# A change to a kernel

A Trainium2 kernel in raw Bass. Each change is traced through the code before it is run; then its result is given, and at the end why.

## The inputs

The reference program's inputs, by name, type and shape:

~~~text
x: float32 [1024, 512]
src: int32 [32768]
dst: int32 [32768]
L0_gnn_weight: float32 [512, 512]
L0_gnn_bias: float32 [512]
L0_ffn_Wg: float32 [512, 8]
L0_ffn_bg: float32 [8]
L0_ffn_W1: float32 [8, 512, 256]
L0_ffn_b1: float32 [8, 256]
L0_ffn_W2: float32 [8, 256, 512]
L0_ffn_b2: float32 [8, 512]
L0_ffn_Ws1: float32 [512, 256]
L0_ffn_bs1: float32 [256]
L0_ffn_Ws2: float32 [256, 512]
L0_ffn_bs2: float32 [512]
L1_gnn_weight: float32 [8, 512, 512]
L1_gnn_bias: float32 [512]
L1_ffn_weight: float32 [512, 512]
~~~

## The kernel

This version passes the check below. Parts that the changes do not touch are left out, as marked.

~~~python
from contextlib import ExitStack
import concourse.bass as bass
from concourse import mybir
F32 = mybir.dt.float32
F32R = mybir.dt.float32r
BF16 = mybir.dt.bfloat16
I32 = mybir.dt.int32
U32 = mybir.dt.uint32
ALU = mybir.AluOpType
ACT = mybir.ActivationFunctionType
AX_X = mybir.AxisListType.X
ABSMAX = bass.bass_isa.ReduceOp.absmax
MAX = bass.bass_isa.ReduceOp.max
P = 128
N = 1024
D = 512
NB = N // P
# ... lines 18 to 22 left out
NW = N // WD
# ... lines 24 to 28 left out
DPT = N // TILES
# ... lines 30 to 33 left out
NE = 9
F = 256
FB = F // P
# ... lines 37 to 40 left out
HALVES = N // 512
# ... lines 42 to 44 left out
NR = NE - 1
TOP = 2
CHUNKS = TOP * NB
BLKS = (TOP * N + NR * (P - 1)) // P
# ... lines 49 to 54 stand in the diff
LOAD_TURN = (1, 1, 2, 2, 1, 3, 1, 3)
# ... lines 56 to 61 stand in the diff
ROWSUM, DEG0, DINV0, DEG1, DINV1, M2_DINV1, NEG_DINV1, DEG_POS = range(8)
MAGIC = 1.5 * 2.0 ** 20
# ... lines 64 to 74 left out
def build(nc, x_in, src_in, dst_in, w0_in, bias0_in, wg_in, bg_in, w1_in, b1_in, bs1_in, w2_in, b2_in,
          wc_in, bias1_in, wf_in, out):
    ctx = ExitStack()
    with ctx:
        base = (nc.sbuf_base + 31) // 32 * 32
        def at(name, shape, dt, offset):
            return nc.alloc_sbuf_tensor_at(name, shape, dt, offset=base + int(offset * KB))
        def sem(name):
            return ctx.enter_context(nc.semaphore(name))
        AT = at("AT", [P, NB, N], F32R, 0)
# ... lines 85 to 87 left out
        U = 80
        xh = at("xh", [P, 2, D], F32, 200)
        ident = at("ident", [P, P], F32, 204)
# ... lines 91 to 97 left out
        chosen = at("chosen", [P, CHUNKS + 1, NR], BF16, 205.5625)
        degs = at("degs", [P, 8, NB], F32, 205.875)
# ... lines 100 to 123 left out
        pair = at("pair", [P, 5, NB], F32, 207.5)
# ... lines 125 to 127 left out
        S = at("S", [P, NB, N], F32R, U + 64)
# ... lines 129 to 150 left out
        off = at("off", [P, 4], F32, 31.6875)
# ... lines 152 to 170 left out
        wcol = at("wcol", [NW, 4], F32, U + 74)
        tabf = at("tabf", [1, NW + 1], F32, U + 74.25)
        tab = at("tab", [1, 2 * NW + 1], I32, U + 75)
        W = at("W", [P, place(NR - 1) + 1, 4 * KD * F], F32R, 0)
        exp_raw = [at(f"exp_raw{e}", [P, 2 * KD * F], F32, 16 * place(e) + 8) for e in range(NR)]
        ws1_raw = at("ws1_raw", [P, KD, F], F32, U + 60)
        ws2_raw = at("ws2_raw", [P, FB, D], F32, U + 116)
        h_raw = at("h_raw", [P, FB, N], F32, U + 104)
        ws1_hi = at("ws1_hi", [P, KD, F], F32R, U + 56)
        ws1_lo = at("ws1_lo", [P, KD, F], F32R, U + 60)
        h_hi = at("h_hi", [P, FB, N], F32R, U + 96)
        h_lo = at("h_lo", [P, FB, N], F32R, U + 104)
# ... lines 183 to 188 stand in the diff
        places = at("places", [1, BLKS], I32, 203.75)
        picks = at("picks", [BR, BLKS + 1], F32R, 203.875)
        xb_hi = at("xb_hi", [P, 2, D], F32R, 32)
        xb_lo = at("xb_lo", [P, 2, D], F32R, 36)
        hb = at("hb", [P, 2, F], F32, 40)
        hb_hi = at("hb_hi", [P, 2, F], F32R, 42)
        hb_lo = at("hb_lo", [P, 2, F], F32R, 44)
# ... lines 196 to 199 left out
        mixed = at("mixed", [P, TOP, NB, D], F32, U + 48)
# ... lines 201 to 207 left out
        topi = at("topi", [P, TOP, NB], F32, T + 7.75)
        pos = at("pos", [P, CHUNKS, NR], F32, T + 8)
        own_pos = at("own_pos", [P, CHUNKS, NR], F32, T + 8.5)
        cnt_i = at("cnt_i", [P, 2, NR], I32, T + 9)
# ... lines 212 to 228 left out
        deg_row = at("deg_row", [1, N], F32, U + 92)
        xhT = at("xhT", [P, KD, N], F32, U + 32)
        xq = at("xq", [P, KD, N], BF16, U + 84)
        wq = at("wq", [P, KD, D], BF16, U + 0)
        qtmp_w = [[at(f"qtmp_w{c}{n}", [P, 1, D], F32, U + 4 + 6 * c + 2 * n) for n in range(3)] for c in range(2)]
        x_magic = at("x_magic", [P, KD, N], BF16, U + 48)
# ... lines 235 to 237 left out
        bank = [ctx.enter_context(nc.psum_tensor(f"bank{i}", [P, 512], F32)) for i in range(8)]
        x_spill = nc.dram_tensor("x_spill", [P, NB, D], F32, kind="Internal").ap()
        at_dram = nc.dram_tensor("at_dram", [P, NB, N], F32, kind="Internal").ap()
        x_dram = nc.dram_tensor("x_dram", [N, D], F32, kind="Internal").ap()
        y_dram = nc.dram_tensor("y_dram", [TOP * N + BLKS * P, D], F32, kind="Internal").ap()
# ... lines 243 to 249 left out
        wg_split = sem("wg_split")
        wg_hi_done = sem("wg_hi_done")
# ... lines 252 to 264 stand in the diff
        oh_used = sem("oh_used")
        win_done = sem("win_done")
# ... lines 267 to 297 left out
        b12_ld = sem("b12_ld")
        b12_hi_done = sem("b12_hi_done")
        b12_ready = sem("b12_ready")
        deg_rows = sem("deg_rows")
# ... lines 302 to 307 stand in the diff
        ws_ld = sem("ws_ld")
        ws_hi_done = sem("ws_hi_done")
# ... lines 310 to 326 left out
        shared_done = sem("shared_done")
        x_summed = sem("x_summed")
        at_back = sem("at_back")
        spilled = sem("spilled")
        degmax_ready = sem("degmax_ready")
# ... lines 332 to 338 stand in the diff
        wc_ld = sem("wc_ld")
        wchi_done = sem("wchi_done")
# ... lines 341 to 379 left out
        def _(sp):
# ... lines 381 to 390 left out
            def load_expert(e):
                raw = exp_raw[e]
                for k, w in enumerate((w1_in, w2_in)):
                    sp.dma_start(raw[:, k * KD * F:(k + 1) * KD * F].rearrange("p (k n) -> p k n", k=(KD, FB)[k]),
# ... lines 395 to 402 left out
            sp.dma_start(ws2_raw[:, :, :], w2_in[NR].rearrange("(k p) n -> p k n", p=P)).then_inc(ws_ld, 16)
# ... lines 404 to 408 left out
            sp.dma_start(ws1_raw[:, :, :], w1_in[NR].rearrange("(k p) n -> p k n", p=P)).then_inc(ws_ld, 16)
            sp.wait_ge(b12_zero, 1)
# ... lines 411 to 416 stand in the diff
            for m in range(NB - 1):
                store_rows(m)
# ... lines 419 to 442 left out
            for i in range(YS):
                sp.wait_ge(scattered[i], 16 * ((BLKS - i + YS - 1) // YS))
# ... lines 445 to 451 stand in the diff
            with sp.Fori(2, KC) as s:
                load_cheb(s)
# ... lines 454 to 470 left out
        def _(pool):
            steps = [0]
            def link(ins):
                steps[0] += 1
                ins.then_inc(pool_step, 1)
                pool.wait_ge(pool_step, steps[0])
# ... lines 477 to 492 left out
            nc.gpsimd.tensor_copy(identb[:, :], ident[:, :]).then_inc(consts, 1)
# ... lines 494 to 496 left out
            nc.gpsimd.memset(chosen[:, :, :], 0.0).then_inc(consts, 1)
            nc.gpsimd.memset(starts[:, :, :], 0.0).then_inc(consts, 1)
            nc.gpsimd.memset(onesb[:, :], 1.0).then_inc(consts, 1)
            nc.gpsimd.memset(expert[:, :], float(NR)).then_inc(consts, 1)
# ... lines 501 to 518 left out
            def ln_rows(i, m):
# ... lines 520 to 522 left out
                nc.gpsimd.tensor_scalar(shift[:, i, m:m + 1], meanvar[:, i, m, 0:1], rstd[:, i, m:m + 1], -1.0,
                                        ALU.mult, ALU.mult).then_inc(ln_rstd, 1)
            def split_lo(out_lo, raw, hi, done):
                nc.gpsimd.tensor_tensor(out_lo, raw, hi.bitcast(F32), ALU.subtract).then_inc(done, 1)
            def x_biased(m):
                pool.wait_ge(ln_norm, m + 1)
                nc.gpsimd.tensor_tensor(x[:, m, :], x[:, m, :], bias0[:, :], ALU.add).then_inc(xb_ready, 1)
# ... lines 530 to 537 left out
            for m in range(NB):
# ... lines 539 to 541 left out
                nc.gpsimd.tensor_tensor(degs[:, DINV0, m:m + 1], degs[:, DEG0, m:m + 1], nhalf[:, 0:1], ALU.pow).then_inc(dinv0_ready, 1)
                nc.gpsimd.tensor_tensor(d, d.bitcast(F32), ident[:, :], ALU.add).then_inc(s_ready, 1)
# ... lines 544 to 546 left out
            nc.gpsimd.memset(b12_raw[:, :], 0.0).then_inc(b12_zero, 1)
# ... lines 548 to 574 left out
                pool.wait_ge(wchi_done, s + 1)
                split_lo(wc_lo[i][:, :, :], wc_raw[:, :, :], wc_hi[i][:, :, :], wclo_done)
# ... lines 577 to 583 stand in the diff
                    cheb_lo(2 * t + i + 2, i)
            pool.wait_ge(x_back, 16)
            pool.wait_ge(bias1_ld, 16)
            def xr_biased(m):
                nc.gpsimd.tensor_tensor(xr[:, m, :], xr[:, m, :], bias1[:, :], ALU.add).then_inc(xr_ready, 1)
# ... lines 589 to 597 left out
            for m in range(ADDED_BY_DMA):
                pool.wait_ge(fp8_scaled, m + 1)
                nc.gpsimd.dma_start(out[m * P:(m + 1) * P, :], scaled_out[:, m, :], accum_op=ALU.add).then_inc(out_added, 16)
        @block.scalar
        def _(act):
            def copy(out_ap, in_ap, done, scale=1.0):
                nc.scalar.activation(out_ap, in_ap, ACT.Copy, scale=scale).then_inc(done, 1)
# ... lines 605 to 619 left out
            act.wait_ge(idx_rows, 1)
            copy(slo[:, :], slo_i[:, :], idx_rows)
            act.wait_ge(idx_turned, 1)
# ... lines 623 to 668 left out
            def expert_hi(e):
                act.wait_ge(exp_ld[LOAD_LANE[e]], 32 * LOAD_TURN[e])
                copy(W[:, place(e), 0:2 * KD * F], exp_raw[e][:, :], exp_hi_done)
            def shared_hi(hi, raw, n):
                act.wait_ge(ws_ld, 16 * n)
                copy(hi, raw, ws_hi_done)
            def hidden(j):
# ... lines 676 to 679 left out
                copy(h_hi[:, f, cols], h_raw[:, f, cols], hhi_done)
            expert_hi(0)
            expert_hi(1)
            for m in range(NB + 1):
# ... lines 684 to 690 left out
                    turn_hi(1, m - 1)
                if m == 1:
# ... lines 693 to 699 stand in the diff
            hidden(3)
            act.wait_ge(topdiff, 1)
            nc.scalar.activation(pair[:, 1, :], pair[:, 0, :], ACT.Exp).then_inc(topexp, 1)
# ... lines 703 to 709 left out
            def cheb_hi(s, i):
# ... lines 711 to 713 left out
                copy(wc_hi[i][:, :, :], (wc_raw0 if isinstance(s, int) and s == 0 else wc_raw)[:, :, :], wchi_done)
            def block_hi(b):
                act.wait_ge(xb_turned, b + 1)
                copy(xb_hi[:, b % 2, :], bank[6 + b % 2][:, :], xb_hi_done)
            block_hi(0)
            block_hi(1)
            for b in range(BLKS):
                act.wait_ge(hb_done, b + 1)
                nc.scalar.activation(hb[:, b % 2, :], bank[(0, 3)[b % 2]][:, 0:F], ACT.Relu).then_inc(hb_kept, 1)
# ... lines 723 to 725 left out
                copy(hb_hi[:, b % 2, :], bank[4 + b % 2][:, 0:F], hb_hi_done)
                if b + 4 < NR:
                    if b == 0:
                        act.wait_ge(b12_ready, 1)
# ... lines 730 to 735 stand in the diff
            act.wait_ge(shared_done, NB)
            for half in range(HALVES):
                act.wait_ge(deg_rows, half + 1)
                copy(deg_row[:, half * 512:half * 512 + 512], bank[DEG_BANKS[half]][0:1, :], deg_rows_kept)
            for m in range(NB + 4):
# ... lines 741 to 745 left out
                    turn_hi(2, m - 1)
                if m >= 4:
# ... lines 748 to 754 stand in the diff
            act.wait_ge(spilled, 16 * NB)
            with act.Fori(0, 3) as t:
# ... lines 757 to 762 left out
            def scaled_x(c):
# ... lines 764 to 767 left out
                copy(xhT[:, :, cols], xhT[:, :, cols], x_scaled, scale=x_scale)
# ... lines 769 to 799 left out
        def _(dve):
# ... lines 801 to 803 left out
            def link(ins):
                chain[1] += 1
                ins.then_inc(dve_step[chain[0]], 1)
                dve.wait_ge(dve_step[chain[0]], chain[1])
# ... lines 808 to 810 left out
            def turn_lo(i, m):
                dve.wait_ge(ln_hi, NB * i + m + 1)
                cols = slice(m * P, (m + 1) * P)
                nc.vector.tensor_tensor(xT_lo[:, :, cols], bank[turn_bank(i, m)][:, :].rearrange("p (k n) -> p k n", k=KD),
                                        xT_hi[:, :, cols].bitcast(F32), ALU.subtract).then_inc(ln_lo, 1)
# ... lines 816 to 819 left out
            nc.vector.tensor_scalar(slo_i[:, :], src_i[:, :], SL - 1, None, ALU.bitwise_and).then_inc(idx_rows, 1)
            link(nc.vector.tensor_reduce(tilemm_i[:, 1, :], halves, AX_X, ALU.max))
            nc.vector.scalar_tensor_tensor(joint[:, :], dst_i[:, :], float(SH), shi_i[:, :], ALU.mult, ALU.add).then_inc(idx_rows, 1)
            dve.wait_ge(consts, 1)
            link(nc.vector.scalar_tensor_tensor(tilemm[:, :, :], tilemm_i[:, :, :], 1.0, tileno[:, :, :],
                                                ALU.mult, ALU.subtract))
            nc.vector.tensor_reduce(off[:, 0:1], tilemm[:, 1, :], AX_X, ALU.max)
# ... lines 827 to 839 stand in the diff
            dve.wait_ge(consts, 4)
            def one_hot(out, idx, g, width):
                shape = [P, TG // 2, width, 2]
                tiles = idx[:, g * TG:(g + 1) * TG].rearrange("p (t o h) -> p t o h", o=1, h=2).broadcast_to(shape)
                j = jconst[:, 0:width, :].rearrange("p (o n) h -> p o n h", o=1).broadcast_to(shape)
# ... lines 845 to 851 left out
            def w0_low():
                dve.wait_ge(w0_split, 1)
                nc.vector.tensor_tensor(w0_lo[:, :, :], w0_raw[:, :, :], w0_hi[:, :, :].bitcast(F32), ALU.subtract).then_inc(w0_split, 1)
# ... lines 855 to 871 left out
            def general_path():
# ... lines 873 to 878 left out
                for c in range(2):
                    nc.vector.tensor_scalar(diag[:, c, :], ident[:, :], pairmm[:, c:c + 1], None, ALU.mult).then_inc(diag_ready, 1)
                dve.wait_ge(index_rows, 1)
                link(nc.vector.tensor_scalar(wmask[:, 0, :], bank[3][0:NW, 0:PAIRS], wstart[:, 1:2], None, ALU.is_lt))
                link(nc.vector.scalar_tensor_tensor(wmask[:, 1, :], bank[3][0:NW, PAIRS:2 * PAIRS], wstart[:, 0:1],
                                                    wmask[:, 0, :], ALU.is_ge, ALU.mult))
                nc.vector.scalar_tensor_tensor(wsel[:, 0, :], wmask[:, 1, :], -float(PAIRS), iotap[:, 0, :], ALU.mult, ALU.add)
                link(nc.vector.tensor_tensor(wsel[:, 1, :], wmask[:, 1, :], iotap[:, 1, :], ALU.mult))
                nc.vector.tensor_reduce(wcol[:, 0:1], wsel[:, 0, :], AX_X, ALU.min)
# ... lines 888 to 894 stand in the diff
                nc.vector.tensor_tensor(tab[:, NW + 1:2 * NW + 1], bank[3][0:1, P:P + NW], tabf[:, 0:NW], ALU.subtract).then_inc(tab_ready, 1)
                dve.wait_ge(tab_ready, 2)
                for kt in range(NB):
                    for w in range(2 * WG * kt, 2 * WG * (kt + 1)):
# ... lines 899 to 901 left out
                        with dve.Fori(first, after) as v:
                            dve.wait_ge(oh_used, v + 1)
                            slot = v & (RING - 1)
                            for h in range(2):
                                tile = (v + shift) * 2 + h
                                nc.vector.tensor_scalar(oh_row[:, bass.ds(slot, 1), h, :], iotab[:, :].rearrange("p (a n) -> p a n", a=1),
                                                        wbase[:, w:w + 1], jT[:, bass.ds(tile, 1)], ALU.add, ALU.is_equal)
# ... lines 909 to 927 left out
            for m in range(NB + 1):
# ... lines 929 to 931 left out
                if m < NB:
# ... lines 933 to 935 left out
                    nc.vector.scalar_tensor_tensor(S[:, m, :], B[:, m, :], 1.0, bank[BT_BANKS[m % 4]][:, :].bitcast(BF16), ALU.mult, ALU.max,
                                                   accum_out=degs[:, ROWSUM, m:m + 1]).then_inc(s_rows, 1)
                if m == 0:
                    turn_lo(0, NB - 1)
                if m:
                    dve.wait_ge(y_hi_ready, m)
                    nc.vector.scalar_tensor_tensor(y_lo[:, m - 1, :], y[:, m - 1, :], degs[:, DINV0, m - 1:m], y_hi[:, m - 1, :].bitcast(F32),
                                                   ALU.mult, ALU.subtract).then_inc(y_lo_ready, 1)
            def expert_lo(e, k):
                dve.wait_ge(exp_hi_done, e + 1)
                part = slice(k * KD * F, (k + 1) * KD * F)
                raw, lo, hi = exp_raw[e][:, part], W[:, place(e), 2 * KD * F:][:, part], W[:, place(e), 0:2 * KD * F][:, part]
                op = nc.vector.tensor_tensor(lo, raw, hi.bitcast(F32), ALU.subtract)
                if k == 1:
                    op.then_inc(exp_lo_done, 1)
            def shared_weights_lo(lo, raw, hi, n):
                dve.wait_ge(ws_hi_done, n)
                nc.vector.tensor_tensor(lo[:, :, :], raw[:, :, :], hi[:, :, :].bitcast(F32), ALU.subtract).then_inc(ws_lo_done, 1)
            def shared_lo(j):
# ... lines 955 to 962 stand in the diff
                return ap.rearrange("p (a o) -> p a o", o=1).broadcast_to([ap.shape[0], ap.shape[1], n])
            def tall(ap, n):
                return ap.rearrange("p (o a) -> p o a", o=1).broadcast_to([ap.shape[0], n, ap.shape[1]])
            def gates(first, after):
# ... lines 967 to 969 left out
                link(nc.vector.tensor_tensor(gate[:, rows, :], logits[:, rows, 0:8], tall(bgb[:, :], after - first), ALU.add))
                link(nc.vector.tensor_tensor(gate[:, rows, :], logits[:, rows, 8:16], gate[:, rows, :], ALU.add))
# ... lines 972 to 977 left out
            for m in range(NB + 2):
                if m < NB:
                    dve.wait_ge(gcn_done, m + 1)
                    nc.vector.scalar_tensor_tensor(x[:, m, :], bank[GCN_BANKS[m % 4]][:, :], degs[:, DINV0, m:m + 1], x[:, m, :],
                                                   ALU.mult, ALU.add).then_inc(gcn_kept, 1)
# ... lines 983 to 996 left out
                if m == 6:
# ... lines 998 to 1000 left out
                    nc.vector.tensor_scalar(picks[:, BLKS:], expert[:, BLKS:], number_mod[0:BR, 0:1], None, ALU.is_equal).then_inc(b12_ready, 1)
# ... lines 1002 to 1010 left out
            nc.vector.tensor_tensor(chosen[:, 0:CHUNKS, :], wide(experts, NR), tall(iota8[:, :], CHUNKS), ALU.is_equal).then_inc(chosen_ready, 1)
            nc.vector.tensor_tensor(pair[:, 0, :], top8[:, :, 1], top8[:, :, 0], ALU.subtract).then_inc(topdiff, 1)
# ... lines 1013 to 1031 left out
            nc.vector.tensor_tensor(oh_slot[:, :, :, :], slot_b[:, 0, :].rearrange("p (t o h) -> p t o h", o=1, h=2).broadcast_to(pairs),
                                    spread[:, :, :].rearrange("p (o n) h -> p o n h", o=1).broadcast_to(pairs), ALU.is_equal).then_inc(onehots_ready, 1)
# ... lines 1034 to 1039 left out
            nc.vector.tensor_scalar(from_row[:, :], to_row[:, :], N - 1, None, ALU.bitwise_and).then_inc(ids_ready, 1)
# ... lines 1041 to 1045 left out
            nc.vector.tensor_tensor(places[:, :], expert[0:1, 0:BLKS], moved[:, :], ALU.add).then_inc(places_ready, 1)
# ... lines 1047 to 1049 left out
            shared_out(1)
            shared_out(2)
            expert_lo(1, 0)
            shared_out(3)
            def block_lo(b):
                dve.wait_ge(xb_hi_done, b + 1)
                nc.vector.tensor_tensor(xb_lo[:, b % 2, :], bank[6 + b % 2][:, :], xb_hi[:, b % 2, :].bitcast(F32), ALU.subtract).then_inc(xb_lo_done, 1)
# ... lines 1057 to 1061 left out
            def cheb_lo(s, k):
# ... lines 1063 to 1065 left out
                op = nc.vector.tensor_tensor(wc_lo[s][:, ks, :], raw[:, ks, :], wc_hi[s][:, ks, :].bitcast(F32), ALU.subtract)
                if k == 1:
                    op.then_inc(wclo_done, 1)
            block_lo(0)
            expert_lo(1, 1)
# ... lines 1071 to 1076 stand in the diff
                if b:
                    block_out(b - 1)
                dve.wait_ge(hb_hi_done, b + 1)
                nc.vector.tensor_tensor(hb_lo[:, b % 2, :], bank[4 + b % 2][:, 0:F], hb_hi[:, b % 2, :].bitcast(F32), ALU.subtract).then_inc(hb_lo_done, 1)
                if b + 3 < NR:
                    for k in range(2):
                        expert_lo(b + 3, k)
                if b == NR:
                    dve.wait_ge(topexp, 1)
                    link(nc.vector.tensor_scalar(pair[:, 2, :], pair[:, 1, :], 1.0, None, ALU.add))
                    link(nc.vector.reciprocal(pair[:, 3, :], pair[:, 2, :]))
                    link(nc.vector.tensor_tensor(pair[:, 4, :], pair[:, 1, :], pair[:, 3, :], ALU.mult))
                if NR < b <= NR + 2:
# ... lines 1090 to 1116 stand in the diff
                if m == 3:
                    dve.wait_ge(deg1_pow, 1)
# ... lines 1119 to 1125 stand in the diff
                    scaled_lo(0, m - 7, 0)
                if m in (NB, NB + 1):
                    cheb_lo(1, m - NB)
            def take_xw(s, m, i):
                dve.wait_ge(xw_done, NB * s + m + 1)
                nc.vector.tensor_tensor(bs[i][:, m, :], bank[m % 4][:, :], bs[i][:, m, :], ALU.subtract).then_inc(xw_taken, 1)
            def propagate(s, m, i, factor, banks=4):
                dve.wait_ge(prop_done, NB * (s - 1) + m + 1)
                dve.wait_ge(xw_taken, NB * s + m + 1)
                return nc.vector.scalar_tensor_tensor(bs[i][:, m, :], bank[4 + m % banks][:, :], degs[:, factor, m:m + 1], bs[i][:, m, :],
                                                      ALU.mult, ALU.add).then_inc(b_done, 1)
# ... lines 1137 to 1181 left out
            def x_plus(c):
# ... lines 1183 to 1186 left out
                nc.vector.scalar_tensor_tensor(sums, x_magic[:, :, cols], 1.5 * 2.0 ** 14, xhT[:, :, cols], ALU.max, ALU.add).then_inc(x_step, 1)
            def x_minus(c):
                cols, sums = x_part(c)
                dve.wait_ge(x_step, c + 1)
                nc.vector.scalar_tensor_tensor(xq[:, :, cols], x_magic[:, :, cols], 1.5 * 2.0 ** 14, sums, ALU.max, ALU.subtract).then_inc(xq_ready, 1)
            S7 = KC - 1
            def add_x(m):
                dve.wait_ge(xw_taken, NB * S7 + m + 1)
                dve.wait_ge(xr_ready, m + 1)
                nc.vector.tensor_tensor(bs[1][:, m, :], bs[1][:, m, :], xr[:, m, :], ALU.add).then_inc(x_added, 1)
# ... lines 1197 to 1237 left out
            nc.vector.tensor_scalar(x_scale, x_unscale, FP8_MAX, None, ALU.mult).then_inc(xscale_ready, 1)
            dve.wait_ge(xscale_ready, 1)
            link(nc.vector.reciprocal(x_unscale, x_scale))
            nc.vector.scalar_tensor_tensor(out_scale, x_unscale, -1.0, w_unscale, ALU.mult, ALU.mult).then_inc(xscale_ready, 1)
            dve.wait_ge(wq_ready, KD)
            dve.wait_ge(xscale_ready, 2)
            def add_out(m):
                dve.wait_ge(fp8_done, m + 1)
                nc.vector.scalar_tensor_tensor(bs[1][:, m, :], bank[m][:, :], out_scale, bs[1][:, m, :],
                                               ALU.mult, ALU.add).then_inc(out_ready, 1)
# ... lines 1248 to 1255 left out
        def _(pe):
            def mm(out_ap, lhsT, rhs, start, stop):
                return nc.tensor.matmul(out_ap, lhsT, rhs, start=start, stop=stop)
            def product(out_ap, terms, first=0, after=None):
                for n in range(first, len(terms) if after is None else after):
                    a, c = terms[n]
                    last = mm(out_ap, a, c, n == 0, n == len(terms) - 1)
                return last
            def turn(i, m):
# ... lines 1265 to 1267 left out
                for k in range(KD):
                    last = nc.tensor.transpose(bank[turn_bank(i, m)][:, k * P:(k + 1) * P], normed(i, m)[:, k * P:(k + 1) * P], ident[:, :])
                last.then_inc(ln_turned, 1)
            def x_times(w_hi_ap, w_lo_ap, m):
                rows = slice(m * P, (m + 1) * P)
                t = []
                for k in range(KD):
                    t.append((xT_hi[:, k, rows], w_hi_ap[:, k, :]))
                    t.append((xT_hi[:, k, rows], w_lo_ap[:, k, :]))
                    t.append((xT_lo[:, k, rows], w_hi_ap[:, k, :]))
                return t
            pe.wait_ge(consts, 5)
            pe.wait_ge(idx_rows, 3)
            for c, rows in enumerate((joint, slo)):
# ... lines 1282 to 1289 stand in the diff
                if m == 0:
                    pe.wait_ge(w0_split, 2)
# ... lines 1292 to 1294 left out
            def turn_counts(k, banks):
# ... lines 1296 to 1298 left out
                for h in range(NB):
                    last = nc.tensor.transpose(bank[banks[h // 4]][:, (h % 4) * P:(h % 4 + 1) * P], A[:, h, k * P:(k + 1) * P], ident[:, :])
# ... lines 1301 to 1319 left out
            def clear(g):
                if g >= 3:
                    pe.wait_ge(win_kept, 2 * (g - 2))
                mm(bank[g % 3][:, :], zerob[:, :], jconst[:, 0:P, :].rearrange("p (o n) h -> p o (n h)", o=1).broadcast_to([P, 2, 2 * P]),
                   True, False)
            def sorted_path():
                clear(0)
                for kt in range(NB):
                    for g in (2 * kt, 2 * kt + 1):
                        pe.wait_ge(oh_ready, g + 1)
                        for n in range(TG):
# ... lines 1331 to 1333 left out
                            for w in (g - 1, g, g + 1):
                                lo, hi = max(start, 512 * w), min(start + RC, 512 * w + 512)
                                if 0 <= w < NG and lo < hi:
                                    final = w == g - 1 and n == 2 or w == g == NG - 1 and n == TG - 1
                                    last = mm(bank[w % 3][:, lo - 512 * w:hi - 512 * w], oh_cols[g % 3][:, n // 2, :, n % 2],
# ... lines 1339 to 1341 left out
                    between(kt)
            def general_path():
# ... lines 1344 to 1350 stand in the diff
                for kt in range(NB):
                    for g in (2 * kt, 2 * kt + 1):
                        if g >= 3:
                            pe.wait_ge(win_kept, 2 * (g - 2))
                        for q in range(WG):
                            w = g * WG + q
                            sums = bank[g % 3][:, q * SL:(q + 1) * SL]
                            mm(sums, zerob[:, :], iotab[:, :], True, False)
                            first = pe.value_load(tab[0:1, w:w + 1], min_val=0, max_val=NW * PAIRS)
                            after = pe.value_load(tab[0:1, w + 1:w + 2], min_val=1, max_val=NW * PAIRS)
                            with pe.Fori(first, after) as v:
                                pe.wait_ge(oh_ready, v + 1)
                                slot = v & (RING - 1)
                                for h in range(2):
                                    last = mm(sums, oh_col[:, bass.ds(slot, 1), h, :], oh_row[:, bass.ds(slot, 1), h, :], False, False)
                                last.then_inc(oh_used, 1)
                            last = mm(sums, zerob[:, :], iotab[:, :], False, True)
# ... lines 1368 to 1403 left out
            def hidden_part(j, first=0, after=None):
                f, half = j % FB, j // FB
# ... lines 1406 to 1413 left out
                pe.wait_ge(ln_lo, NB + 4 * half + 4)
# ... lines 1415 to 1440 left out
            nc.tensor.transpose(bank[6][0:1, 0:P], mult_max, ident[:, :]).then_inc(big_all, 1)
            hidden_part(2, 0, 6)
            pe.wait_ge(chosen_ready, 1)
            flat = chosen[:, :, :].rearrange("p j e -> p (j e)")
            every = (CHUNKS + 1) * NR
            mm(bank[1][:, 0:every], earlier[:, :], flat, True, False)
            for n in range(1, CHUNKS + 1):
                last = mm(bank[1][:, n * NR:every], onesb[:, 0:1].broadcast_to([P, P]), flat[:, 0:every - n * NR], False, n == CHUNKS)
# ... lines 1449 to 1453 left out
            for j in range(CHUNKS):
                last = mm(bank[2][:, 0:2 * BLKS], oh_slot[:, j // 2, :, j % 2], ids[:, j, :, :].rearrange("p c n -> p (c n)"), j == 0, j == CHUNKS - 1)
            last.then_inc(ids_done, 1)
            def shared_out(m):
                pe.wait_ge(hlo_done, 2 + m // EARLY * 2)
                rows = slice(m * P, (m + 1) * P)
                t = []
                for f in range(FB):
# ... lines 1462 to 1469 stand in the diff
            for m in range(EARLY):
                shared_out(m)
            def block_turn(b):
# ... lines 1473 to 1475 left out
                for k in range(KD):
                    last = nc.tensor.transpose(bank[6 + b % 2][:, k * P:(k + 1) * P], xs[:, b % XS, k * P:(k + 1) * P], ident[:, :])
                last.then_inc(xb_turned, 1)
            def weights(where, layer, part, n):
                width = (F, D)[layer]
                first = part * 2 * KD * F + layer * KD * F + n * width
                return W[:, bass.ds(where, 1), first:first + width]
            def block_hidden(b, where):
                pe.wait_ge(xb_lo_done, b + 1)
                pe.wait_ge(exp_lo_done, min(b, NR - 1) + 1)
# ... lines 1486 to 1488 left out
                for k in range(KD):
                    hi, lo = (part[:, b % 2, k * P:(k + 1) * P] for part in (xb_hi, xb_lo))
                    t.append((hi, weights(where, 0, 0, k)))
                    t.append((hi, weights(where, 0, 1, k)))
                    t.append((lo, weights(where, 0, 0, k)))
                t.append((picks[:, b:b + 1].broadcast_to([BR, P]), b12[:, 0:F]))
                product(bank[(0, 3)[b % 2]][:, 0:F], t).then_inc(hb_done, 1)
            def block_hidden_turn(b):
# ... lines 1497 to 1499 left out
                for f in range(FB):
                    last = nc.tensor.transpose(bank[4 + b % 2][:, f * P:(f + 1) * P], hb[:, b % 2, f * P:(f + 1) * P], ident[:, :])
                last.then_inc(hb_turned, 1)
            def block_out(b, where):
# ... lines 1504 to 1507 left out
                for f in range(FB):
                    hi, lo = (part[:, b % 2, f * P:(f + 1) * P] for part in (hb_hi, hb_lo))
# ... lines 1510 to 1516 stand in the diff
            pe.wait_ge(places_ready, 1)
            where = {0: place_of(0)}
# ... lines 1519 to 1521 left out
            pe.wait_ge(x_summed, EARLY)
            for b in range(BLKS):
# ... lines 1524 to 1526 left out
                if b + 1 < BLKS:
                    where[b + 1] = place_of(b + 1)
# ... lines 1529 to 1534 stand in the diff
                    pe.wait_ge(wchi_done, s + 1)
# ... lines 1536 to 1551 left out
                t = [(cast(AT[:, k, rows]), cast(part[:, k, :])) for k in range(NB) for part in (c_hi[i], c_lo[i])]
                product(bank[4 + m % banks][:, :], t).then_inc(prop_done, 1)
# ... lines 1554 to 1568 stand in the diff
                turn(2, 0)
                turn(2, 1)
                for m in range(NB):
# ... lines 1572 to 1578 stand in the diff
                    for m in range(NB):
                        prop(s, m, 1 - i, cast, 2 if final else 4)
# ... lines 1581 to 1596 left out
            nc.tensor.transpose(bank[0][:, 0:P], amax_wide[:, :], ident[:, :]).then_inc(amax_turned, 1)
# ... lines 1598 to 1609 left out
    rows = lambda a: np.asarray(a)
# ... lines 1611 to 1634 left out
~~~

## The check

Each version is built for the chip and then run in the instruction-level simulator with its race detector on. The run must end, and the outputs must be finite and agree with the reference within bounds. A version can fail by a data race, a semaphore race, a deadlock, NaN or inf, wrong values, a read of memory that it has not written, or a refusal by the build. The simulator fills memory that was never written with NaN and refuses most reads of bytes that still belong to an earlier tile.

## Change 1, to the kernel above

~~~diff
--- before.py
+++ after.py
@@ -49,6 +49,7 @@
 PARKED = 2
 BR = P
 LOW = 32
+GR = 3 * LOW
 XS, YS = 5, 3
 BEHIND = 4
 LOAD_LANE = (0, 1, 0, 1, 2, 0, 3, 1)
@@ -56,6 +57,7 @@
 XROWS = 4
 EARLY = NB // 2
 SHARED_BANKS = (4, 5, 0, 3)
+SUMS = NB + EARLY
 DEG_BANKS = (1, 2)
 GATES = 5
 KB = 1024
@@ -183,6 +185,9 @@
         xrows = at("xrows", [P, XROWS, D], F32, U + 48)
         b12_raw = at("b12_raw", [BR, F + D], F32, U + 32)
         b12 = at("b12", [BR, F + D], F32R, 200)
+        G = at("G", [P, NB, GR], F32R, U + 32)
+        gT = at("gT", [GR, N], F32R, U + 36)
+        g_parts = at("g_parts", [P, TOP + 1, NB, NR], F32, U + 40)
         to_row = at("to_row", [P, BLKS], U32, 203)
         from_row = at("from_row", [P, BLKS], U32, 203.125)
         spread = at("spread", [P, P, 2], BF16, 203.25)
@@ -252,13 +257,10 @@
         idx_rows = sem("idx_rows")
         idx_turned = sem("idx_turned")
         idx_kept = sem("idx_kept")
-        off_ready = sem("off_ready")
-        off_row = sem("off_row")
         path_ready = sem("path_ready")
         slow_consts = sem("slow_consts")
         diag_ready = sem("diag_ready")
         index_rows = sem("index_rows")
-        wcol_ready = sem("wcol_ready")
         tab_ready = sem("tab_ready")
         first_rows = sem("first_rows")
         oh_ready = sem("oh_ready")
@@ -302,6 +304,9 @@
         deg_rows_kept = sem("deg_rows_kept")
         topdiff = sem("topdiff")
         topexp = sem("topexp")
+        g_ready = sem("g_ready")
+        g_turned = sem("g_turned")
+        g_kept = sem("g_kept")
         exp_ld = [sem(f"exp_ld{i}") for i in range(4)]
         exp_hi_done = sem("exp_hi_done")
         exp_lo_done = sem("exp_lo_done")
@@ -332,7 +337,6 @@
         big_all = sem("big_all")
         big_ready = sem("big_ready")
         deg1_done = sem("deg1_done")
-        deg1_kept = sem("deg1_kept")
         deg1_pow = sem("deg1_pow")
         dinv1_ready = sem("dinv1_ready")
         b_zero = sem("b_zero")
@@ -411,6 +415,7 @@
             for row in (0, LOW):
                 sp.dma_start(b12_raw[row:row + NE, 0:F], b1_in).then_inc(b12_ld, 16)
                 sp.dma_start(b12_raw[row:row + NE, F:], b2_in).then_inc(b12_ld, 16)
+            sp.dma_start(b12_raw[2 * LOW:2 * LOW + NR, F:], b2_in[0:NR, :]).then_inc(b12_ld, 16)
             def store_rows(m):
                 sp.wait_ge(ln_norm, NB + m + 1)
                 sp.dma_start(x_dram[m * P:(m + 1) * P, :], normed(1, m)).then_inc(rows_stored, 16)
@@ -445,7 +450,7 @@
             for m in range(NB):
                 sp.dma_start(mixed[:, :, m, :], y_dram[0:TOP * N, :].rearrange("(c n) d -> n c d", c=TOP)[m * P:(m + 1) * P, :, :]).then_inc(x_ld[m], 16)
             for m in range(NB):
-                sp.wait_ge(x_summed, NB + m + 1)
+                sp.wait_ge(x_summed, SUMS + m + 1)
                 sp.dma_start(x_spill[:, m, :], x[:, m, :]).then_inc(spilled, 16)
                 if m == 1:
                     load_cheb(1)
@@ -577,7 +582,7 @@
             for m in range(NB):
                 ln_rows(2, m)
                 if m == 1:
-                    pool.wait_ge(deg1_kept, 1)
+                    pool.wait_ge(dinv1_ready, 1)
                     nc.gpsimd.tensor_tensor(degs[:, DINV1, :], degs[:, DEG1, :], nhalf[:, :], ALU.pow).then_inc(deg1_pow, 1)
             with pool.Fori(0, 3) as t:
                 for i in range(2):
@@ -693,7 +698,7 @@
                     shared_hi(ws2_hi[:, :, :], ws2_raw[:, :, :], 2)
                     shared_hi(ws1_hi[:, :, :], ws1_raw[:, :, :], 2)
                 if m == 3:
-                    act.wait_ge(b12_ld, 64)
+                    act.wait_ge(b12_ld, 80)
                     copy(b12[:, :], b12_raw[:, :], b12_hi_done)
             expert_hi(2)
             hidden(2)
@@ -730,6 +735,9 @@
                     expert_hi(b + 4)
                 if b == 2 * NB + 4:
                     cheb_hi(0, 0)
+            act.wait_ge(g_turned, 1)
+            for half in range(2):
+                copy(gT[:, half * EARLY * P:(half + 1) * EARLY * P], bank[6 + half][0:GR, :], g_kept)
             def scaled_hi(s, m, i):
                 act.wait_ge(b_done, NB * s + m + 1)
                 copy(c_hi[i][:, m, :], bs[i][:, m, :], chi_done, scale=degs[:, DINV1, m:m + 1])
@@ -748,7 +756,7 @@
                     act.wait_ge(xw_done, m - 3)
                     copy(bs[0][:, m - 4, :], bank[m % 4][:, :], b_done)
                     if m == 4:
-                        act.wait_ge(dinv1_ready, 1)
+                        act.wait_ge(dinv1_ready, 2)
                     scaled_hi(0, m - 4, 0)
                 if m in (5, 6):
                     cheb_hi_part(m - 5)
@@ -827,13 +835,13 @@
             link(nc.vector.tensor_reduce(off[:, 1:2], tilemm[:, 0, :], AX_X, ALU.min))
             nc.vector.tensor_scalar(off[:, 2:3], off[:, 0:1], float(REACH - 1 - BELOW), None, ALU.subtract)
             link(nc.vector.tensor_scalar(off[:, 3:4], off[:, 1:2], -1.0, -float(BELOW), ALU.mult, ALU.add))
-            nc.vector.tensor_tensor(off[:, 0:1], off[:, 2:3], off[:, 3:4], ALU.max).then_inc(off_ready, 1)
+            nc.vector.tensor_tensor(off[:, 0:1], off[:, 2:3], off[:, 3:4], ALU.max).then_inc(idx_rows, 1)
             dve.wait_ge(idx_turned, 1)
             turned = bank[2][:, 0:2 * P].rearrange("p (h t) -> p t h", h=2)
             dve.wait_ge(consts, 3)
             nc.vector.tensor_tensor(rel[:, :].rearrange("p (t h) -> p t h", h=2), turned,
                                     tbase[:, :].rearrange("p (t h) -> p t h", h=2), ALU.subtract).then_inc(idx_kept, 1)
-            dve.wait_ge(off_row, 1)
+            dve.wait_ge(idx_turned, 2)
             link(nc.vector.tensor_reduce(offall[:, :], bank[3][0:1, 0:P], AX_X, ALU.max))
             nc.vector.tensor_scalar(unsorted[:, :], offall[:, :], 0.0, None, ALU.is_gt).then_inc(path_ready, 1)
             dve.wait_ge(idx_kept, 2)
@@ -888,7 +896,7 @@
                 link(nc.vector.tensor_reduce(wcol[:, 1:2], wsel[:, 1, :], AX_X, ALU.max))
                 link(nc.vector.tensor_scalar(wcol[:, 2:3], wcol[:, 0:1], float(PAIRS - 1), None, ALU.min))
                 link(nc.vector.tensor_tensor(wcol[:, 3:4], wcol[:, 1:2], wcol[:, 2:3], ALU.subtract))
-                nc.vector.tensor_scalar(wcol[:, 3:4], wcol[:, 3:4], 1.0, None, ALU.max).then_inc(wcol_ready, 1)
+                nc.vector.tensor_scalar(wcol[:, 3:4], wcol[:, 3:4], 1.0, None, ALU.max).then_inc(diag_ready, 1)
                 dve.wait_ge(index_rows, 2)
                 link(nc.vector.tensor_copy(tabf[:, :], bank[3][0:1, 0:NW + 1]))
                 nc.vector.tensor_copy(tab[:, 0:NW + 1], tabf[:, :]).then_inc(tab_ready, 1)
@@ -955,8 +963,12 @@
                 dve.wait_ge(hhi_done, j + 1)
                 f, cols = j % FB, slice(j // FB * 512, j // FB * 512 + 512)
                 nc.vector.tensor_tensor(h_lo[:, f, cols], h_raw[:, f, cols], h_hi[:, f, cols].bitcast(F32), ALU.subtract).then_inc(hlo_done, 1)
+            def bias_out(m):
+                dve.wait_ge(shared_done, EARLY + 2 * m + 2)
+                nc.vector.scalar_tensor_tensor(x[:, m, :], bank[6 + m % 2][:, :], 0.5, x[:, m, :],
+                                               ALU.mult, ALU.add).then_inc(x_summed, 1)
             def shared_out(m):
-                dve.wait_ge(shared_done, m + 1)
+                dve.wait_ge(shared_done, m + 1 if m < EARLY else 2 * m + 1 - EARLY)
                 nc.vector.scalar_tensor_tensor(x[:, m, :], bank[SHARED_BANKS[m % EARLY]][:, :], 0.5, x[:, m, :],
                                                ALU.mult, ALU.add).then_inc(x_summed, 1)
             def wide(ap, n):
@@ -1071,6 +1083,20 @@
             block_lo(1)
             for k in range(2):
                 expert_lo(2, k)
+            def gate_rows():
+                nc.vector.memset(G[:, :, :].bitcast(F32), 0.0)
+                for c in range(TOP):
+                    last = nc.vector.scalar_tensor_tensor(g_parts[:, c, :, :], chosen[:, c * NB:(c + 1) * NB, :], 2.0, wide(pair[:, 3 + c, :], NR),
+                                                          ALU.mult, ALU.mult)
+                link(last)
+                link(nc.vector.tensor_tensor(g_parts[:, TOP, :, :], g_parts[:, 0, :, :], g_parts[:, 1, :, :], ALU.add))
+                for row in (LOW, 0):
+                    last = nc.vector.tensor_copy(G[:, :, row:row + NR], g_parts[:, TOP, :, :])
+                for row in (LOW, 0):
+                    nc.vector.memset(G[:, EARLY:, row + NR:row + NE].bitcast(F32), 1.0)
+                link(last)
+                nc.vector.tensor_tensor(G[:, :, 2 * LOW:2 * LOW + NR], g_parts[:, TOP, :, :], G[:, :, 0:NR].bitcast(F32), ALU.subtract)\
+                    .then_inc(g_ready, 1)
             for b in range(BLKS):
                 if b + 2 < BLKS:
                     block_lo(b + 2)
@@ -1090,27 +1116,30 @@
                     shared_lo(b - NR + 1)
                 if b >= BLKS - 2:
                     cheb_lo(0, b - BLKS + 2)
+                if b == BLKS - 3:
+                    gate_rows()
             block_out(BLKS - 1)
             def scaled_lo(s, m, i):
                 dve.wait_ge(chi_done, NB * s + m + 1)
                 nc.vector.scalar_tensor_tensor(c_lo[i][:, m, :], bs[i][:, m, :], degs[:, DINV1, m:m + 1], c_hi[i][:, m, :].bitcast(F32),
                                                ALU.mult, ALU.subtract).then_inc(clo_done, 1)
-            for m in range(EARLY, NB):
-                shared_out(m)
+            for m in range(EARLY):
+                shared_out(EARLY + m)
+                bias_out(m)
             for m in range(NB + 7):
                 if m == 2:
                     dve.wait_ge(deg1_done, 1)
                     nc.vector.tensor_scalar(degs[:, DEG_POS, :], bank[4][:, 0:NB], 0.0, None, ALU.is_gt)
-                    nc.vector.tensor_scalar(degs[:, DEG1, :], bank[4][:, 0:NB], 1e-30, None, ALU.max).then_inc(deg1_kept, 1)
+                    nc.vector.tensor_scalar(degs[:, DEG1, :], bank[4][:, 0:NB], 1e-30, None, ALU.max).then_inc(dinv1_ready, 1)
                 if m < NB:
                     dve.wait_ge(x_ld[m], 32)
-                    dve.wait_ge(x_summed, m + 1)
+                    dve.wait_ge(x_summed, SUMS)
                     for c in range(TOP):
                         last = nc.vector.scalar_tensor_tensor(x[:, m, :], mixed[:, c, m, :], pair[:, 3 + c, m:m + 1], x[:, m, :], ALU.mult, ALU.add)
                         if c == 0:
                             link(last)
                     last.then_inc(x_summed, 1)
-                    dve.wait_ge(x_summed, NB + m + 1)
+                    dve.wait_ge(x_summed, SUMS + m + 1)
                     ln_stats(2, m, x[:, m, :])
                 if 2 <= m < NB + 2:
                     turn_lo(2, m - 2)
@@ -1119,7 +1148,7 @@
                     link(nc.vector.tensor_tensor(degs[:, DINV1, :], degs[:, DINV1, :], degs[:, DEG_POS, :], ALU.mult))
                     nc.vector.tensor_scalar(degs[:, M2_DINV1, :], degs[:, DINV1, :], -2.0, None, ALU.mult)
                     nc.vector.tensor_scalar(degs[:, NEG_DINV1, :], degs[:, DINV1, :], -1.0, None, ALU.mult).then_inc(dinv1_ready, 1)
-                    dve.wait_ge(dinv1_ready, 1)
+                    dve.wait_ge(dinv1_ready, 2)
                 if m >= 7:
                     dve.wait_ge(b_done, m - 6)
                     nc.vector.engine_nop().then_inc(xw_taken, 1)
@@ -1282,8 +1311,8 @@
                 for h in range(2):
                     last = nc.tensor.transpose(bank[2 + 2 * c][:, h * P:(h + 1) * P], rows[:, h * P:(h + 1) * P], ident[:, :])
             last.then_inc(idx_turned, 1)
-            pe.wait_ge(off_ready, 1)
-            nc.tensor.transpose(bank[3][0:1, 0:P], off[:, 0:1], ident[:, :]).then_inc(off_row, 1)
+            pe.wait_ge(idx_rows, 3)
+            nc.tensor.transpose(bank[3][0:1, 0:P], off[:, 0:1], ident[:, :]).then_inc(idx_turned, 1)
             def y_block(m):
                 pe.wait_ge(ln_lo, m + 1)
                 pe.wait_ge(ln_hi, m + 1)
@@ -1344,7 +1373,7 @@
                 pe.wait_ge(slow_consts, 7)
                 pe.wait_ge(diag_ready, 2)
                 mm(bank[3][0:NW, 0:2 * PAIRS], ones_w[:, :], diag[:, :, :], True, True).then_inc(index_rows, 1)
-                pe.wait_ge(wcol_ready, 1)
+                pe.wait_ge(diag_ready, 3)
                 mm(bank[3][0:1, 0:NW + 1], wcol[:, 3:4], tri[:, :], True, True)
                 mm(bank[3][0:1, P:P + NW], wcol[:, 2:3], ident[0:NW, 0:NW], True, True).then_inc(index_rows, 1)
                 pe.wait_ge(tab_ready, 2)
@@ -1462,8 +1491,16 @@
                     t.append((h_hi[:, f, rows], ws2_hi[:, f, :]))
                     t.append((h_hi[:, f, rows], ws2_lo[:, f, :]))
                     t.append((h_lo[:, f, rows], ws2_hi[:, f, :]))
-                t.append((picks[:, BLKS:BLKS + 1].broadcast_to([BR, P]), b12[:, F:]))
+                if m < EARLY:
+                    t.append((picks[:, BLKS:BLKS + 1].broadcast_to([BR, P]), b12[:, F:]))
+                else:
+                    pe.wait_ge(g_kept, 2)
+                    t.append((gT[:, rows], b12[0:GR, F:]))
                 product(bank[SHARED_BANKS[m % EARLY]][:, :], t).then_inc(shared_done, 1)
+            def bias_out(m):
+                if m >= 2:
+                    pe.wait_ge(x_summed, EARLY + 2 * (m - 2) + 2)
+                mm(bank[6 + m % 2][:, :], gT[:, m * P:(m + 1) * P], b12[0:GR, F:], True, True).then_inc(shared_done, 1)
             pe.wait_ge(ws_lo_done, 2)
             pe.wait_ge(b12_ready, 2)
             pe.wait_ge(relu_done, 4)
@@ -1510,7 +1547,6 @@
                     t.append((hi, weights(where, 1, 0, f)))
                     t.append((hi, weights(where, 1, 1, f)))
                     t.append((lo, weights(where, 1, 0, f)))
-                t.append((picks[:, b:b + 1].broadcast_to([BR, P]), b12[:, F:]))
                 product(bank[1 + b % 2][:, :], t).then_inc(yb_done, 1)
             def place_of(b):
                 return pe.value_load(places[0:1, b:b + 1], min_val=0, max_val=place(NR - 1))
@@ -1529,6 +1565,10 @@
                 if b:
                     block_out(b - 1, where[b - 1])
                 block_hidden_turn(b)
+            pe.wait_ge(g_ready, 1)
+            for m in range(NB):
+                last = nc.tensor.transpose(bank[6 + m // EARLY][0:GR, m % EARLY * P:(m % EARLY + 1) * P], G[:, m, :].bitcast(F32), ident[:, :])
+            last.then_inc(g_turned, 1)
             block_out(BLKS - 1, where[BLKS - 1])
             def xw(s, m, i):
                 if m == 0:
@@ -1554,15 +1594,16 @@
             def cheb(cast):
                 pe.wait_ge(hb_lo_done, BLKS)
                 pe.wait_ge(hb_kept, BLKS)
-                for m in range(EARLY, NB):
-                    shared_out(m)
+                for m in range(EARLY):
+                    shared_out(EARLY + m)
+                    bias_out(m)
                 pe.wait_ge(yb_kept, BLKS)
                 pe.wait_ge(at_back, 16 * NB)
                 for half in range(HALVES):
                     product(bank[DEG_BANKS[half]][0:2, :], [(cast(onecol[:, :]), cast(AT[:, k, half * 512:half * 512 + 512])) for k in range(NB)])\
                         .then_inc(deg_rows, 1)
                 pe.wait_ge(deg_rows_kept, 2)
-                pe.wait_ge(x_summed, NB)
+                pe.wait_ge(x_summed, SUMS)
                 for m in range(NB):
                     last = nc.tensor.transpose(bank[4][:, m:m + 1], deg_row[:, m * P:(m + 1) * P], ident[0:1, 0:1])
                 last.then_inc(deg1_done, 1)
@@ -1572,7 +1613,7 @@
                     xw(0, m, 0)
                     if m + 2 < NB:
                         turn(2, m + 2)
-                pe.wait_ge(deg1_kept, 1)
+                pe.wait_ge(dinv1_ready, 1)
                 def step(s, i, final=False):
                     xw(s, 0, i)
                     xw(s, 1, i)
~~~

### Trace

1. The hunks in order.
- Constants `GR` = 96 and `SUMS` = 8 + 4 = 12.
- New buffers `G` (U+32), `gT` (U+36) and `g_parts` (U+40).
- `off_ready`, `off_row`, `wcol_ready` and `deg1_kept` are removed. `g_ready`, `g_turned` and `g_kept` are added.
- SP makes one more load into `b12_raw` rows 64 to 71, and the spill wait moves to `SUMS + m + 1`.
- Pool waits on `dinv1_ready` 1.
- ACT waits on `b12_ld` 80, copies banks 6 and 7 into `gT`, and waits on `dinv1_ready` 2.
- DVE: `off` increments `idx_rows`, the wait for the off row becomes `idx_turned` 2, and `wcol` increments `diag_ready`. `bias_out` and `gate_rows` are new, the `shared_done` indices change, and `dinv1_ready` serves twice.
- PE: the off transpose waits on `idx_rows` 3 and increments `idx_turned`. `wcol` is awaited at `diag_ready` 3. The late shared products use `gT`, and `bias_out` uses banks 6 and 7. The block bias term is dropped, and eight transposes of `G` are added.

2. Space for the new buffers. `G` takes 8·96·4 = 3072 B, so it covers U+32 to U+35. `gT` takes 4096 B, U+36 to U+40. `g_parts` takes 3·8·8·4 = 768 B, U+40 to U+40.75. `mixed` and `xrows` begin at U+48. `b12_raw` is (256+512)·4 = 3072 B at U+32, under `G`. Its last full use is the `b12` preparation before the block loop; PE waits on `b12_ready` 2 and the block loop's DVE work follows that. Some other tenants of U+36 sit in omitted lines and stay open.

3. `b12_ld`: two rows with two loads each give 64, and the new load makes 80. ACT waits on 80, the full total, so all loads have landed. The new rows 64 to 71 fill only columns F onward. The F part stays at the memset's zero, so hidden-layer picks that name those rows add nothing.

4. `idx_rows`. Which increments exist now?
- DVE: `tensor_scalar(slo_i...).then_inc(idx_rows, 1)`.
- ACT, after `act.wait_ge(idx_rows, 1)`: `copy(slo[:, :], slo_i[:, :], idx_rows)`.
- DVE: `joint` `.then_inc(idx_rows, 1)`.
- New, DVE: `nc.vector.tensor_tensor(off[:, 0:1], ...).then_inc(idx_rows, 1)`.
Before the change the first three made exactly 3, and `pe.wait_ge(idx_rows, 3)` needed all of them. Now the total is 4.

5. Does anything hold the new increment back until ACT's copy is complete or PE's first wait is past? Between `joint` and `off`, DVE waits on `consts` 1 and on its own link steps. Neither involves ACT's copy. `dve.wait_ge(idx_turned, 1)` comes after `off`, so it does not order it. One legal schedule: `slo_i` gives 1, `joint` gives 2, `off` gives 3, with ACT still inside its copy. PE's first wait then passes and its transposes read `slo` before it is written. In another schedule ACT supplies the third increment. So different increments can meet one wait.

6. The second wait: `pe.wait_ge(idx_rows, 3)` ahead of `nc.tensor.transpose(bank[3][0:1, 0:P], off[:, 0:1], ident[:, :])`. PE has already seen 3 at the first wait, so this one adds nothing. With `slo_i`, `slo` and `joint` counted, the value is 3 while DVE may still be reducing `off`. No other printed line orders DVE's `off` write before PE's read. `pe.wait_ge(consts, 5)` concerns Pool's constants only. Thus `off` is also read unordered. Both faults have the same root: the count of 3 names neither `slo` nor `off` for certain.

7. `idx_turned`: both increments come from PE. The Trainium skill's TensorE page says matmuls complete in program order, so 1 means the index turns and 2 the off row. DVE's wait on 2 is sound, and so is ACT's wait on 1.

8. `diag_ready`: two from the `diag` loop, then a third from `wcol`, all on DVE. PE waits on 2, then 3. DVE's third lies behind `index_rows` 1, which follows PE's wait on 2. This merge holds.

9. `dinv1_ready`: DVE gives 1 with `DEG1` at m = 2. Pool's power waits on 1, and `deg1_pow` gates the second increment at m = 3. ACT waits on 2 at m = 4. PE's wait on 1 protects bank 4, whose reads end with the first increment. These counts fit.

10. `shared_done` and `x_summed`. Early products give 4. Late pairs give 5, 6, then 7, 8, up to 12. `shared_out(4)` waits on 2·4+1−4 = 5 and `bias_out(0)` on 6; for m = 3 the waits are 11 and 12. DVE adds give 4, then 8 more, which is 12 = `SUMS`. PE's `bias_out(2)` waits on 4+2 = 6, which is when `bias_out(0)` has left bank 6. The mixing step starts at 12 and its own increments carry on from 13.

11. `gate_rows` at b = BLKS−3. `pair` 3 and 4 were linked at b = NR. The zero memset is followed by a link before the copies, and the copies are linked before the subtraction. The ones at rows 8 and 40 for tiles 4 to 7 give the shared bias there, while tiles 0 to 3 receive it from `picks`. The factor 2 cancels the later 0.5. PE turns `G` into banks 6 and 7 after all `xb_lo_done`. ACT copies them, and `pe.wait_ge(g_kept, 2)` stands before the first use of `gT` and before bias products overwrite those banks.

12. Weighing. The gate and bias rework keeps its counts. The `idx_rows` merge does not: four increments from two engines meet a wait of 3 twice. The earlier wait, before the `joint` and `slo` transposes, is already ambiguous, since `off` can stand in for ACT's `slo`. The later one leaves `off` unordered, which a detector could report as a data race instead. The ambiguous wait is met first in program order and exists whatever the timing, so a semaphore race on `idx_rows` is the forecast, with a data race on `off` or `slo` as the second candidate.

Verdict before the run: it fails with a semaphore race (chance of passing: 4 in 100).

### Result

The version failed with a data race.

~~~text
RaceCondition: Single-core race (core 0)
WRITE(off_105) without proper synchronization with prior op READ(off_105) which is PE instruction #5, but this WRITE is only synchronized with PE instructions through #0.
Prior Instruction I-8312 :  PE Matmult wait:S[idx_rows]>=3 out=[dt.float32@bank3_set:[[512, 1], [1, 128]]] in=[dt.float32@ident_54_set:[[128, 128], [1, 128]], dt.float32@off_105_set:[[4, 128], [1, 1]]] start_tensor_calc=True stop_tensor_calc=True is_transpose=True tile_size=(128, 32) tile_position=(0, 0)  update:S[idx_turned]++1
Current Instruction I-1613 : DVE TensorReduce wait:S[dve_step0]>=2 out=[dt.float32@off_105_set:[[4, 128], [1, 1]]] in=[dt.float32@tilemm_103_set+2:[[4, 128], [1, 2]]] op=AluOpType.max axis=AxisListType.X 
~~~

## Trying a fix

Step 6 found it. PE #5, instruction I-8312, transposes `off_105` on `idx_rows` >= 3, a count reachable without `off`; DVE's TensorReduce I-1613, an earlier writer of `off`, is therefore unordered against that read. Both PE waits must count all four increments, which also secures step 5's `slo`.

~~~diff
--- before.py
+++ after.py
@@ -1307,10 +1307,10 @@
                 return t
             pe.wait_ge(consts, 5)
-            pe.wait_ge(idx_rows, 3)
+            pe.wait_ge(idx_rows, 4)
             for c, rows in enumerate((joint, slo)):
                 for h in range(2):
                     last = nc.tensor.transpose(bank[2 + 2 * c][:, h * P:(h + 1) * P], rows[:, h * P:(h + 1) * P], ident[:, :])
             last.then_inc(idx_turned, 1)
-            pe.wait_ge(idx_rows, 3)
+            pe.wait_ge(idx_rows, 4)
             nc.tensor.transpose(bank[3][0:1, 0:P], off[:, 0:1], ident[:, :]).then_inc(idx_turned, 1)
             def y_block(m):
~~~

Four is the full total, so each PE read follows `joint`, `slo` and the last write of `off`. DVE reaches `off` without `idx_turned`, and ACT's copy needs only the first increment, so no cycle appears. The merged semaphore stays. The remaining risk is a second fault hidden so far, chiefly a left-out tenant near U+36 or a left-out wait on `shared_done` or `x_summed`; the printed counts fit, so passing is more likely. Chance of passing: 79 in 100.

The patched version passed the check.

The pass confirms that waiting for all four increments removes the reported race and shows no second fault in the check; the patched version was not run on a chip. It orders more than needed: the `joint` and `slo` transposes now wait for `off` as well. Keeping `off_ready` for `off`, with the first wait at 3, would mend it too, at the price of that merge. The second wait at 4 is now redundant, so the words "Both PE waits must count all four increments" are right only of the first wait.

## Why change 1 failed

A wait orders a read only if its count cannot be reached without the event meant, and a wait for a value that the same engine has already seen orders nothing new unless the semaphore has been lowered in between. Both follow from the lines themselves. Before the change `off_ready`, incremented only by the final `off` write, protected this read.

A chip would be harmed too. The Trainium skill's overview page says that engines run in parallel and synchronize only through semaphores. PE could therefore turn an unfinished `off`, and `unsorted`, which comes from it, would be computed from wrong data (not run).

The trace in hindsight. Step 12 went wrong in its ranking. Steps 4 and 6 had the cause: a total of 4, and a second wait that "adds nothing". Step 12 then put first the wait that "is met first in program order and exists whatever the timing".

For the first wait actually to pass with `off` in place of `slo`, ACT's single `slo` copy has to lag behind six DVE instructions, from the `tilemm` operation to the `off` maximum, three of them linked. The second wait fails when the copy arrives earlier than that. The instruction counts on the two engines make the data race on `off` the likelier report.

Step 5's ambiguity between ACT's and DVE's third increment follows from the code: the `off` increment is ordered neither after the first wait nor after ACT's. The result does not report it. The patched version does not have it, since its first wait needs all 4 increments. The merges into `idx_turned`, `diag_ready` and `dinv1_ready` stay in the patched version, as steps 7 to 9 held.

To carry over. When a semaphore is folded into another, recount its total, raise each wait whose event now comes at a higher count, and check that the added increment cannot stand in for another at an earlier wait. Here, raising only the second wait to 4 would leave step 5's ambiguity at the first. Where one miscount allows two faults, compare how much work each engine has before its increment.
